# A change to a kernel

A Trainium2 kernel in raw Bass. Each change is traced through the code before it is run; then its result is given, and at the end why.

## The inputs

From the reference program:

~~~python
kernel_name = 'mk_flamingo_gated_d1_seqx_r4_d9c9ec'
~~~

The reference program's inputs, by name, type and shape:

~~~text
x: float32 [4, 512, 512]
ctx_1024: float32 [4, 512, 256]
g_xattn: float32 [1]
g_ffn: float32 [1]
L0_xattn_Wq: float32 [128, 256]
L0_xattn_bq: float32 [128]
L0_xattn_Wk: float32 [128, 256]
L0_xattn_bk: float32 [128]
L0_ffn_Wr: float32 [64, 512]
L0_ffn_router_bias: float32 [64]
L0_ffn_affinity: float32 [64, 4]
L0_ffn_te_W1: float32 [256, 512]
L0_ffn_te_b1: float32 [256]
L0_ffn_te_W2: float32 [4, 256]
L0_ffn_te_b2: float32 [4]
L0_ffn_Wg: float32 [64, 512, 128]
L0_ffn_Wu: float32 [64, 512, 128]
L0_ffn_Wd: float32 [64, 128, 512]
L0_ffn_Sg: float32 [2, 512, 512]
L0_ffn_Su: float32 [2, 512, 512]
L0_ffn_Sd: float32 [2, 512, 512]
~~~

## The kernel

This version passes the check below.

~~~python
import numpy as np
import concourse.bass as bass
from concourse import mybir
from contextlib import ExitStack
B, T, D, C, DK = 4, 512, 512, 256, 128
E, F, KTOP, ND, NSH = 64, 128, 4, 4, 2
NT = B * T // 128
NTILE = E + 63
PAR = {}
def _layout():
    at = 0
    for name, w in (("wq", 256), ("wk", 256), ("bqk", 2), ("g", 2), ("eps", 1), ("ident", 128), ("rb", 64), ("wr", 256),
                    ("te1", 1024), ("tb1", 2), ("te2", 8), ("tb2", 4), ("aff", 256), ("iota", 64),
                    ("iota128", 64), ("mean", 1), ("half", 128), ("tri", 128), ("one", 128)):
        PAR[name] = (at, at + w)
        at += w
    return at
PARW = _layout()
PAR1 = PAR["ident"][1]
PRE, EVERY, DYN = 6, 4, 32
class Queues:
    def __init__(self, nc, ctx):
        self.nc, self.ctx = nc, ctx
        self.lists = {e: [] for e in ("pe", "act", "dve", "pool", "sp")}
        self.sems, self.count = {}, {}
    def sem(self, name):
        if name not in self.sems:
            self.sems[name] = self.ctx.enter_context(self.nc.semaphore(name))
            self.count[name] = 0
        return self.sems[name]
    def add(self, engine, f, waits=(), sig=None, by=1):
        waits = [w for w in waits if w is not None]
        out = None
        sem = None
        if sig is not None:
            sem = self.sem(sig)
            self.count[sig] += by
            out = (sig, self.count[sig])
        self.lists[engine].append(("op", f, waits, sem, by))
        return out
    def dma(self, engine, f, waits, sig):
        return self.add(engine, f, waits, sig, 16)
    def begin_if(self, engines, i):
        for e in engines:
            self.lists[e].append(("if", i))
    def end_if(self, engines):
        for e in engines:
            self.lists[e].append(("endif",))
    def play(self, name, eng, cond):
        todo = self.lists[name]
        seen = {}
        def run(at, local):
            while at < len(todo):
                item = todo[at]
                if item[0] == "op":
                    _, f, waits, sem, by = item
                    for s, v in waits:
                        if max(seen.get(s, 0), local.get(s, 0)) < v:
                            eng.wait_ge(self.sems[s], v)
                            local[s] = v
                    ins = f(eng)
                    if sem is not None:
                        ins.then_inc(sem, by)
                    at += 1
                elif item[0] == "if":
                    with eng.If(cond(eng, item[1])):
                        at = run(at + 1, dict(local))
                else:
                    return at + 1
            return at
        run(0, seen)
class Ring:
    def __init__(self, bufs):
        self.bufs, self.free, self.n = bufs, [()] * len(bufs), 0
    def take(self):
        i = self.n % len(self.bufs)
        self.n += 1
        return i, self.bufs[i], self.free[i]
    def give(self, i, *readers):
        self.free[i] = readers
def build(nc, x, ctxT, par, wsh, wex, tok, out):
    fp32, i32 = mybir.dt.float32, mybir.dt.int32
    u32 = mybir.dt.uint32
    ALU, ACT, AX = mybir.AluOpType, mybir.ActivationFunctionType, mybir.AxisListType
    ctx = ExitStack()
    with ctx:
        q = Queues(nc, ctx)
        add, dma = q.add, q.dma
        def sb(name, shape, dt=fp32):
            return ctx.enter_context(nc.sbuf_tensor(name, shape, dt))
        NW, NG, NYS = 5, 3, 3
        P_ = sb("par_sb", [128, PARW])
        def p(name, a=0, b=None):
            lo, hi = PAR[name]
            return P_[:, lo + a:(hi if b is None else lo + b)]
        acc = sb("acc", [128, NT, D])
        xTm = sb("xTm", [128, B - 1, 4, T])
        hsm = sb("hsm", [128, 6, 512])
        shw = sb("shw", [128, NSH, 3, 4, 512])
        wall = sb("wall", [128, NW * 1536])
        W = [wall[:, 1536 * i:1536 * i + 1536] for i in range(NW)]
        xgall = sb("xgall", [128, NG * D])
        xg = [xgall[:, D * i:D * i + D] for i in range(NG)]
        work = sb("work", [128, 10 * 1024 // 4 * 4])
        small = sb("small", [128, 96])
        tokid = sb("tokid", [128, NT], i32)
        table = sb("table", [128, 128], i32)
        eid = sb("eid", [1, 66], i32)
        def cut(t, a, shape):
            n = int(np.prod(shape))
            v = t[:, a:a + n]
            if len(shape) == 2:
                v = v.rearrange("p (a b) -> p a b", a=shape[0])
            return v
        cx = [cut(work, 0, [2, 512]), cut(xgall, 0, [2, 512])]
        qs = cut(work, 1024, [512])
        ks = cut(work, 1536, [512])
        Am = [cut(work, 2048, [4, 512]), cut(wall, 0, [4, 512])]
        xn = [cut(work, 4096, [4, 512]), cut(wall, 2048, [4, 512])]
        AT = cut(work, 6144, [4, 512])
        xnT = cut(work, 8192, [4, 512])
        xT = [xTm[:, b, :, :] for b in range(B - 1)] + [xnT]
        hs = [hsm[:, n, :] for n in range(6)] + [cut(work, 6144 + 512 * n, [512]) for n in range(2)]
        ohk = cut(wall, 0, [NT, E])
        cmpv = cut(wall, 1024, [32, 64])[0:1]
        lg, lb, ex, tmp = (cut(wall, 4096 + 256 * n, [4, E]) for n in range(4))
        Msum = cut(wall, 5120, [NT, E])
        Run = cut(wall, 6144, [NT, E])
        cnt = cut(wall, 7168, [8, E])
        slotd = cut(work, 2048, [NT, E])
        xgT = [cut(work, 0 + 512 * i, [4, 128]) for i in range(2)]
        sg = [cut(work, 1024 + 128 * i, [128]) for i in range(2)]
        hh = [cut(work, 1280 + 128 * i, [128]) for i in range(2)]
        ysb = [cut(work, 1536 + 512 * i, [512]) for i in range(NYS)]
        yg = [cut(work, 3072 + 512 * i, [512]) for i in range(6)]
        bank = [ctx.enter_context(nc.psum_tensor(f"bank{i}", [128, 512], fp32)) for i in range(8)]
        xnd = nc.dram_tensor("xnd", (NT * 128, D), fp32)
        tabd = nc.dram_tensor("tabd", (128 * 128, 1), i32)
        yd = nc.dram_tensor("yd", (NTILE * 128, D), fp32)
        t_x, t_cx = {}, {}
        t_par = dma("act", lambda e: e.dma_start(P_[:, 0:PAR1], par[:, 0:PAR1]), (), "d_par")
        t_x, t_cx = {}, {}
        def load_x(b):
            t_x[b] = dma("sp", lambda e: e.dma_start(
                acc[:, 4 * b:4 * b + 4, :], x[b].rearrange("(c p) d -> p c d", p=128)), (), f"d_x{b}")
        def load_cx(b, waits):
            t_cx[b] = dma("sp", lambda e: e.dma_start(cx[b % 2], ctxT[b]), waits, f"d_cx{b % 2}")
        load_x(0)
        load_cx(0, ())
        load_cx(1, ())
        load_x(1)
        t_par2 = dma("sp", lambda e: e.dma_start(P_[:, PAR1:PARW], par[:, PAR1:PARW]), (), "d_par2")
        load_x(2)
        load_x(3)
        t_tok = dma("sp", lambda e: e.dma_start(tokid[:, :], tok), (), "d_tok")
        t_sh = [dma("sp", lambda e, i=i: e.dma_start(shw[:, i, :, :, :], wsh[i]), (), f"d_sh{i}") for i in range(NSH)]
        t_z = add("dve", lambda e: e.memset(table[:, :], 0), (), "zero")
        t_tab0 = dma("sp", lambda e: e.dma_start(
            tabd.ap().rearrange("(a b) o -> a (b o)", b=128), table[:, :]), [t_z], "d_tab0")
        t_zy = []
        def zero_overflow(waits):
            for n in range(4):
                t_zy.append(dma("sp", lambda e, n=n: e.dma_start(
                    yd.ap()[128 * E:, 128 * n:128 * n + 128].rearrange("(t p) d -> p t d", p=128),
                    table[:, :].bitcast(fp32).unsqueeze(1).to_broadcast([128, NTILE - E, 128])), waits, f"d_zy{n}"))
        t_tanh = add("act", lambda e: e.activation(small[:, 0:2], p("g"), ACT.Tanh), [t_par], "tanh")
        tg1, tg2 = small[:, 0:1], small[:, 1:2]
        banks = Ring(bank)
        def pe(f, waits=(), sig=None):
            return add("pe", f, waits, sig)
        def group(ms, waits, sig):
            t = None
            for n, (o, l, r, s0, s1) in enumerate(ms):
                t = pe(lambda e, o=o, l=l, r=r, s0=s0, s1=s1: e.matmul(o, l, r, start=s0, stop=s1),
                       waits if n == 0 else (), sig if n == len(ms) - 1 else None)
            return t
        def transposes(ms, waits, sig):
            t = None
            for n, (o, i) in enumerate(ms):
                t = pe(lambda e, o=o, i=i: e.transpose(o, i, p("ident")), waits if n == 0 else (),
                       sig if n == len(ms) - 1 else None)
            return t
        def evac(o, i, waits, sig):
            return add("act", lambda e: e.activation(o, i, ACT.Copy), waits, sig)
        stats = sb("stats", [128, 4, 6])
        mv = sb("mv", [128, 4, 2])
        rs = sb("rs", [128, 4])
        sd = sb("sd", [128, 4])
        mhalf = sb("mhalf", [128, 4])
        t_mh = add("pool", lambda e: e.memset(mhalf[:, :], -0.5), (), "mh")
        mx = sb("mx", [128, 4])
        nmx = sb("nmx", [128, 4])
        sm = sb("sm", [128, 4])
        ri = sb("ri", [128, 4])
        def layernorm(b, ready):
            done = []
            for c in range(4):
                src = acc[:, 4 * b + c, :]
                t = add("dve", lambda e, c=c, src=src: e.bn_stats(stats[:, c, :], src), [ready[c]], "ln")
                t = add("dve", lambda e, c=c: e.bn_aggr(mv[:, c, :], stats[:, c, :]), [t], "ln")
            t = add("pool", lambda e: e.tensor_scalar(sd[:, :], mv[:, :, 1], 1e-5, None, ALU.add), [t], "sd")
            t = add("pool", lambda e: e.tensor_tensor(rs[:, :], sd[:, :], mhalf[:, :], ALU.pow), [t, t_mh], "sd")
            for c in range(4):
                src = acc[:, 4 * b + c, :]
                done.append(add("dve", lambda e, c=c, src=src: e.tensor_scalar(
                    xn[b % 2][:, c, :], src, mv[:, c, 0:1], rs[:, c:c + 1], ALU.subtract, ALU.mult),
                    [t, *(st["xn_free", b % 2] if c == 0 else ())], "ln"))
            return done
        st = {"xnT_free": (), "qk_free": None, "xT": {}, "xnd": []}
        for n in range(2):
            st["xn_free", n] = st["at_free", n] = ()
        def scores(b):
            z = b % 2
            i0, pq, f0 = banks.take()
            tq = group([(pq[:, :], p("wq", 128 * c, 128 * c + 128), cx[z][:, c, :], c == 0, c == 1) for c in range(2)],
                       [t_par, t_cx[b], *f0], "qk")
            i1, pk, f1 = banks.take()
            tk = group([(pk[:, :], p("wk", 128 * c, 128 * c + 128), cx[z][:, c, :], c == 0, c == 1) for c in range(2)],
                       [*f1], "qk")
            st["cx_free", z] = tk
            if b + 2 < B:
                load_cx(b + 2, [tk])
            tq = add("act", lambda e: e.activation(qs, pq[:, :], ACT.Identity, bias=p("bqk", 0, 1)),
                     [tq, st["qk_free"]], "qs")
            tk = add("act", lambda e: e.activation(ks, pk[:, :], ACT.Identity, bias=p("bqk", 1, 2)),
                     [tk, st["qk_free"]], "ks")
            banks.give(i0, tq)
            banks.give(i1, tk)
            te = []
            for m in range(4):
                i, pb, f = banks.take()
                t = group([(pb[:, :], qs[:, 128 * m:128 * m + 128], ks, True, True)], [tq, tk, *f], "en")
                st["qk_free"] = t
                t1 = add("dve", lambda e, m=m, pb=pb: e.reduce_max(mx[:, m:m + 1], pb[:, :], AX.X), [t], "mx")
                t1 = add("dve", lambda e, m=m: e.tensor_scalar(nmx[:, m:m + 1], mx[:, m:m + 1], -1.0, None, ALU.mult),
                         [t1, st.get(("exp", m))], "mx")
                t2 = add("act", lambda e, m=m, pb=pb: e.activation(
                    Am[z][:, m, :], pb[:, :], ACT.Exp, bias=nmx[:, m:m + 1], accum_out=sm[:, m:m + 1]),
                    [t1, *(st["at_free", z] if m == 0 else ())], "exp")
                st[("exp", m)] = t2
                banks.give(i, t2)
                t3 = add("dve", lambda e, m=m: e.reciprocal(ri[:, m:m + 1], sm[:, m:m + 1]), [t2], "at")
                t3 = add("dve", lambda e, m=m: e.tensor_scalar(Am[z][:, m, :], Am[z][:, m, :], ri[:, m:m + 1], None,
                                                               ALU.mult), [t3], "at")
                te.append(t3)
            st["te", b] = te
        def norm1(b):
            st["ln", b] = layernorm(b, [t_x[b]] * 4)
        def turned(b):
            z = b % 2
            txT = []
            for n in range(4):
                i, pb, f = banks.take()
                t = transposes([(pb[:, 128 * c:128 * c + 128], xn[z][:, c, 128 * n:128 * n + 128]) for c in range(4)],
                               [*st["ln", b], *f], "tr")
                st["xn_free", z] = (t,)
                t = evac(xnT[:, n, :], pb[:, :], [t, *st["xnT_free"]], "xnT")
                banks.give(i, t)
                txT.append(t)
            tAT = []
            for n in range(4):
                i, pb, f = banks.take()
                t = transposes([(pb[:, 128 * m:128 * m + 128], Am[z][:, m, 128 * n:128 * n + 128]) for m in range(4)],
                               [*st["te", b], *f], "tr")
                st["at_free", z] = (t,)
                t = evac(AT[:, n, :], pb[:, :], [t, *st["xnT_free"]], "AT")
                banks.give(i, t)
                tAT.append(t)
            st["tT", b] = [*txT, *tAT]
        def mixed(b):
            tx = []
            for c in range(4):
                i, pb, f = banks.take()
                t = group([(pb[:, :], xnT[:, n, 128 * c:128 * c + 128], AT[:, n, :], n == 0, n == 3)
                           for n in range(4)], [*st["tT", b], *f], "xm")
                st["xnT_free"] = (t,)
                a = acc[:, 4 * b + c, :]
                t = add("dve", lambda e, a=a, pb=pb: e.scalar_tensor_tensor(a, pb[:, :], tg1, a, ALU.mult, ALU.add),
                        [t, t_tanh], "x1")
                banks.give(i, t)
                tx.append(t)
            st[("x1", b)] = tx
        def second_norm(b):
            z = b % 2
            ln = layernorm(b, st[("x1", b)])
            t = dma("sp", lambda e: e.dma_start(
                xnd.ap()[512 * b:512 * b + 512, :].rearrange("(c p) d -> p c d", p=128), xn[z]), ln, f"d_xn{b}")
            st["xnd"].append(t)
            st["store", b] = t
            st["ln2", b] = ln
            if b == 0:
                zero_overflow([t])
        def second_turn(b):
            z = b % 2
            ln, t = st["ln2", b], st["store", b]
            out_t = []
            for c in range(4):
                i, pb, f = banks.take()
                tp = transposes([(pb[:, 128 * k:128 * k + 128], xn[z][:, c, k:512:4]) for k in range(4)],
                                [*ln, *f], "tr")
                tt = evac(xT[b][:, :, 128 * c:128 * c + 128], pb[:, :].rearrange("p (k t) -> p k t", k=4), [tp, *(st["xnT_free"] if b == B - 1 else ())], "xT")
                banks.give(i, tt)
                out_t.append(tt)
            st["xn_free", z] = (tp, t)
            tm = add("dve", lambda e: e.tensor_reduce(small[:, 4 + 4 * b:8 + 4 * b], xT[b], AX.X, ALU.add),
                     out_t, "xms")
            tm2 = add("dve", lambda e: e.tensor_scalar(small[:, 4 + 4 * b:8 + 4 * b], small[:, 4 + 4 * b:8 + 4 * b],
                                                       1.0 / T, None, ALU.mult), [tm], "xms")
            st["xT"][b] = out_t
            st[("xm", b)] = tm2
        def task_hidden(b):
            i, pb, f = banks.take()
            te1 = p("te1").rearrange("p (k j) -> p k j", k=4)
            t = group([(pb[:, j:j + 1], te1[:, k, 128 * j:128 * j + 128], small[:, 4 + 4 * b + k:5 + 4 * b + k],
                        k == 0, k == 3) for j in range(2) for k in range(4)], [st[("xm", b)], t_par2, *f], "h1")
            for j in range(2):
                t1 = add("act", lambda e, j=j: e.activation(small[:, 20 + 2 * b + j:21 + 2 * b + j], pb[:, j:j + 1],
                                                            ACT.Gelu, bias=p("tb1", j, j + 1)), [t], "gelu")
            banks.give(i, t1)
            st[("h1", b)] = t1
        row = sb("row", [1, 4, 80])
        def task_dist(b):
            i, pb, f = banks.take()
            te2 = p("te2").rearrange("p (j n) -> p j n", j=2)
            t = group([(pb[0:1, 0:4], small[:, 20 + 2 * b + j:21 + 2 * b + j], te2[:, j, :], j == 0, j == 1)
                       for j in range(2)], [st[("h1", b)], *f], "l2")
            r = row[:, b, :]
            t = add("dve", lambda e: e.tensor_tensor(r[:, 0:4], pb[0:1, 0:4], p("tb2")[0:1, :], ALU.add), [t], "td")
            banks.give(i, t)
            t = add("dve", lambda e: e.reduce_max(r[:, 8:9], r[:, 0:4], AX.X), [t], "td")
            t = add("dve", lambda e: e.tensor_scalar(r[:, 9:10], r[:, 8:9], -1.0, None, ALU.mult), [t], "td")
            t = add("act", lambda e: e.activation(r[:, 4:8], r[:, 0:4], ACT.Exp, bias=r[:, 9:10],
                                                  accum_out=r[:, 10:11]), [t], "tde")
            t = add("dve", lambda e: e.reciprocal(r[:, 11:12], r[:, 10:11]), [t], "td")
            t = add("dve", lambda e: e.tensor_scalar(r[:, 12:16], r[:, 4:8], r[:, 11:12], None, ALU.mult), [t], "td")
            d = r[:, 16:80]
            aff = p("aff").rearrange("p (n e) -> p n e", n=4)
            t = add("dve", lambda e: e.tensor_scalar(d, aff[0:1, 0, :], r[:, 12:13], None, ALU.mult), [t], "td")
            for n in range(1, 4):
                t = add("dve", lambda e, n=n: e.scalar_tensor_tensor(d, aff[0:1, n, :], r[:, 12 + n:13 + n], d,
                                                                     ALU.mult, ALU.add), [t], "td")
            st[("dom", b)] = t
        v8 = sb("v8", [128, 4, 8])
        i8 = sb("i8", [128, 4, 8], u32)
        i8f = sb("i8f", [128, NT, 8])
        rmx = sb("rmx", [128, 4])
        Zs = sb("Zs", [128, NT])
        Es = sb("Es", [128, 4, NT])
        def bc(ap, shape):
            return ap.to_broadcast(shape)
        def router(b):
            i, pb, f = banks.take()
            wr = p("wr").rearrange("p (k e) -> p k e", k=4)
            ms = []
            for c in range(4):
                o = pb[:, 64 * c:64 * c + 64]
                ms += [(o, xT[b][:, k, 128 * c:128 * c + 128], wr[:, k, :], k == 0, False) for k in range(4)]
                ms += [(o, p("half")[0:1, :], row[:, b, 16:80], False, True)]
            t = group(ms, [*st["xT"][b], st[("dom", b)], *f], "lg")
            t = add("dve", lambda e: e.tensor_copy(lg[:, :, :], pb[:, 0:256].rearrange("p (c e) -> p c e", c=4)),
                    [t, st.get("exr"), st.get(("M", b - 1))], "rt")
            banks.give(i, t)
            t0 = add("dve", lambda e: e.tensor_tensor(lb[:, :, :], lg[:, :, :],
                                                     bc(p("rb").unsqueeze(1), [128, 4, E]), ALU.add), [t], "rt")
            t = add("dve", lambda e: e.tensor_reduce(rmx[:, :], lg[:, :, :], AX.X, ALU.max), [t], "rt")
            t = add("dve", lambda e: e.tensor_tensor(tmp[:, :, :], lg[:, :, :],
                                                     bc(rmx[:, :].unsqueeze(2), [128, 4, E]), ALU.subtract),
                    [t], "rt")
            tex = add("act", lambda e: e.activation(ex[:, :, :], tmp[:, :, :], ACT.Exp), [t], "rexp")
            for c in range(4):
                t = add("dve", lambda e, c=c: e.max(v8[:, c, :], lb[:, c, :]), [t0], "rt")
                t = add("dve", lambda e, c=c: e.max_index(i8[:, c, :], v8[:, c, :], lb[:, c, :]), [t], "rt")
            tx = t
            t = add("dve", lambda e: e.tensor_copy(i8f[:, 4 * b:4 * b + 4, :], i8[:, :, :]), [t], "rt")
            td = add("dve", lambda e: e.tensor_reduce(Zs[:, 4 * b:4 * b + 4], ex[:, :, :], AX.X, ALU.add), [tex], "rt")
            M = Msum[:, 4 * b:4 * b + 4, :]
            tr, ad = {}, {}
            for k in range(4):
                o = (M, lg, lb, lg)[k]
                to = add("dve", lambda e, k=k, o=o: e.tensor_tensor(
                    o, bc(p("iota").unsqueeze(1), [128, 4, E]), bc(i8f[:, 4 * b:4 * b + 4, k:k + 1], [128, 4, E]),
                    ALU.is_equal), [t0 if k == 0 else None, t, tx, td, ad.get(1) if k == 3 else None], "rt")
                tt = add("pool", lambda e, o=o: e.tensor_tensor(tmp, o, ex, ALU.mult), [to, tex, tr.get(k - 1)], "rp")
                ad[k] = tt if k == 0 else add("pool", lambda e, o=o: e.tensor_tensor(M, M, o, ALU.add), [tt], "rp")
                tr[k] = add("dve", lambda e, k=k: e.tensor_reduce(Es[:, k, 4 * b:4 * b + 4], tmp, AX.X, ALU.add),
                            [tt], "rt")
            t = ad[3]
            st[("M", b)] = t
            st["exr"] = tr[3]
            for c in range(4):
                j = 4 * b + c
                if j == 0:
                    t = add("pool", lambda e: e.memset(Run[:, 0, :], 0.0), (), "rp")
                else:
                    t = add("pool", lambda e, j=j: e.tensor_tensor(Run[:, j, :], Run[:, j - 1, :], Msum[:, j - 1, :],
                                                                  ALU.add), [t], "rp")
            st[("R", b)] = t
        slot = cut(work, 0, [4, NT])
        sloti = sb("sloti", [128, 4, NT], i32)
        addr = sb("addr", [128, 4, NT], i32)
        ai = work[:, 64:128].bitcast(i32).rearrange("p (a b) -> p a b", a=4)
        cni = cnt[:, 6:8, :].bitcast(i32)
        wts = sb("wts", [128, 4, NT])
        wz = cut(work, 128, [4, NT])
        def dispatch():
            i2, pc, f2 = banks.take()
            tc = group([(pc[:, 0:64], p("one"), Run[:, NT - 1, :], True, False),
                        (pc[:, 0:64], p("one"), Msum[:, NT - 1, :], False, True)],
                       [st[("R", B - 1)], st[("M", B - 1)], *f2], "pos")
            ps = []
            for half in range(2):
                i, pb, f = banks.take()
                ms = []
                for j in range(8 * half, 8 * half + 8):
                    o = pb[:, 64 * (j % 8):64 * (j % 8) + 64]
                    ms += [(o, p("tri"), Msum[:, j, :], True, False), (o, p("one"), Run[:, j, :], False, True)]
                ps.append((i, pb, group(ms, [*f], "pos")))
            piece()
            st["pos"] = ps[1][2]
            t = add("dve", lambda e: e.tensor_scalar(cni[:, 0, :], pc[:, 0:64], -1.0, None, ALU.add), [tc], "dp")
            banks.give(i2, t)
            t = add("dve", lambda e: e.tensor_scalar(cni[:, 1, :], cni[:, 0, :], 7, None, ALU.arith_shift_right),
                    [t], "dp")
            t = add("dve", lambda e: e.tensor_scalar(cnt[:, 0, :], cni[:, 1, :], 0.0, None, ALU.max), [t], "dp")
            src, step = 0, 1
            while step < 64:
                dst = 1 if src != 1 else 2
                add("dve", lambda e, s=src, d=dst, n=step: e.tensor_copy(cnt[:, d, 0:n], cnt[:, s, 0:n]), [t], "dp")
                t = add("dve", lambda e, s=src, d=dst, n=step: e.tensor_tensor(
                    cnt[:, d, n:64], cnt[:, s, n:64], cnt[:, s, 0:64 - n], ALU.add), [t], "dp")
                src, step = dst, 2 * step
            incl = src
            t1 = add("dve", lambda e: e.tensor_tensor(cnt[:, 3, :], cnt[:, incl, :], cnt[:, 0, :], ALU.subtract),
                     [t], "dp")
            t1 = add("dve", lambda e: e.tensor_scalar(cnt[:, 4, :], cnt[:, 3, :], 63.0, 128.0, ALU.add, ALU.mult),
                     [t1], "dp")
            t1 = add("dve", lambda e: e.tensor_tensor(cnt[:, 5, :], cnt[:, 4, :], p("iota128"), ALU.subtract),
                     [t1], "dp")
            for half, (i, pb, tp) in enumerate(ps):
                v = pb[:, :].rearrange("p (j e) -> p j e", j=8)
                o = slotd[:, 8 * half:8 * half + 8, :]
                t2 = add("dve", lambda e, o=o, v=v: e.tensor_scalar(o, v, 128.0, None, ALU.is_ge), [tp, t1, *st["at_free", 0]],
                         "dp")
                t2 = add("dve", lambda e, o=o: e.tensor_tensor(o, o, bc(cnt[:, 5:6, :], [128, 8, E]), ALU.mult),
                         [t2], "dp")
                t2 = add("dve", lambda e, o=o, v=v: e.tensor_tensor(o, o, v, ALU.add), [t2], "dp")
                banks.give(i, t2)
                t2 = add("dve", lambda e, o=o: e.tensor_tensor(o, o, bc(p("iota128").unsqueeze(1), [128, 8, E]),
                                                               ALU.add), [t2], "dp")
            tsc = []
            piece()
            for k in range(4):
                t3 = add("dve", lambda e, k=k: e.tensor_tensor(
                    ohk, bc(p("iota").unsqueeze(1), [128, NT, E]), bc(i8f[:, :, k:k + 1], [128, NT, E]),
                    ALU.is_equal), [t2, *st["at_free", 1]] if k == 0 else [t3], "dp")
                t3 = add("dve", lambda e: e.tensor_tensor(ohk, ohk, slotd, ALU.mult), [t3], "dp")
                t3 = add("dve", lambda e, k=k: e.tensor_reduce(slot[:, k, :], ohk, AX.X, ALU.add),
                         [t3], "dp")
                t4 = add("dve", lambda e, k=k: e.tensor_copy(sloti[:, k, :], slot[:, k, :]), [t3], "dp")
                ta = add("dve", lambda e, k=k: e.tensor_scalar(ai[:, k, :], sloti[:, k, :], 127, 7, ALU.bitwise_and,
                                                               ALU.logical_shift_left), [t4], "dp")
                tb = add("dve", lambda e, k=k: e.tensor_scalar(addr[:, k, :], sloti[:, k, :], 7, None,
                                                               ALU.logical_shift_right), [t4], "dp")
                tb = add("dve", lambda e, k=k: e.tensor_tensor(addr[:, k, :], addr[:, k, :], ai[:, k, :],
                                                               ALU.bitwise_or), [ta, tb], "dp")
                for j in range(NT):
                    tsc.append(dma("pool", lambda e, j=j, k=k: e.indirect_dma_start(
                        tabd.ap()[:, :], bass.IndirectOffsetOnAxis(ap=addr[:, k, j:j + 1], axis=0),
                        tokid[:, j:j + 1], None), [tb, t_tab0, t_tok], "d_sc"))
                piece()
            st["slots"] = t4
            st["table"] = dma("pool", lambda e: e.dma_start(
                table[:, :], tabd.ap().rearrange("(a b) o -> a (b o)", b=128)), [tsc[-1]], "d_tab")
            for half in range(2):
                a = 32 * half
                t5 = add("dve", lambda e, a=a: e.tensor_tensor(
                    cmpv, bc(cnt[0:1, incl:incl + 1, :], [1, 32, 64]),
                    bc(p("iota", a, a + 32)[0:1, :].unsqueeze(2), [1, 32, 64]), ALU.is_le),
                    [t, *(st["xn_free", 1] if half == 0 else (t5,))], "dp")
                t5 = add("dve", lambda e, a=a: e.tensor_reduce(row[:, 0, a:a + 32], cmpv, AX.X, ALU.add), [t5], "dp")
            add("dve", lambda e: e.tensor_copy(eid[:, 64:65], cnt[0:1, incl, 63:64]), [t5], "dp")
            st["eid"] = add("dve", lambda e: e.tensor_scalar(eid[:, 0:64], row[:, 0, 0:64], 63.0, None, ALU.min),
                            [t5], "dp")
            piece()
            t6 = add("dve", lambda e: e.reciprocal(wz[:, 0, :], Zs[:, :]), [st["exr"]], "dw")
            for k in range(4):
                t6 = add("dve", lambda e, k=k: e.tensor_tensor(wts[:, k, :], Es[:, k, :], wz[:, 0, :], ALU.mult),
                         [t6], "dw")
            t6 = add("dve", lambda e: e.tensor_tensor(wz[:, 1, :], wts[:, 0, :], wts[:, 1, :], ALU.add), [t6], "dw")
            t6 = add("dve", lambda e: e.tensor_tensor(wz[:, 1, :], wz[:, 1, :], wts[:, 2, :], ALU.add), [t6], "dw")
            t6 = add("dve", lambda e: e.tensor_tensor(wz[:, 1, :], wz[:, 1, :], wts[:, 3, :], ALU.add), [t6], "dw")
            t6 = add("dve", lambda e: e.tensor_scalar(wz[:, 1, :], wz[:, 1, :], 1e-8, None, ALU.add), [t6], "dw")
            t6 = add("dve", lambda e: e.reciprocal(wz[:, 2, :], wz[:, 1, :]), [t6], "dw")
            t6 = add("dve", lambda e: e.tensor_scalar(wz[:, 2, :], wz[:, 2, :], tg2, None, ALU.mult),
                     [t6, t_tanh], "dw")
            for k in range(4):
                t6 = add("dve", lambda e, k=k: e.tensor_tensor(wts[:, k, :], wts[:, k, :], wz[:, 2, :], ALU.mult),
                         [t6], "dw")
            st["wts"] = t6
        shared = {"banks": banks, "free_h": {}, "h": {}, "n": 0}
        def up_piece(b, s, c):
            R = shared["banks"]
            i0, pg, f0 = R.take()
            i1, pu, f1 = R.take()
            hc = slice(128 * c, 128 * c + 128)
            w0 = [*st["xT"][b], t_sh[s]]
            tg_ = group([(pg[:, :], shw[:, s, 0, k, hc], xT[b][:, k, :], k == 0, k == 3) for k in range(4)],
                        [*w0, *f0], "sh")
            tu = group([(pu[:, :], shw[:, s, 1, k, hc], xT[b][:, k, :], k == 0, k == 3) for k in range(4)],
                       [*f1], "sh")
            n = 4 * s + c
            ts = add("act", lambda e: e.activation(hs[n], pg[:, :], ACT.Silu),
                     [tg_, *shared["free_h"].get(n, st["xnT_free"] if n > 5 else ())], "silu")
            R.give(i0, ts)
            th = add("dve", lambda e: e.tensor_tensor(hs[n], hs[n], pu[:, :], ALU.mult), [ts, tu], "hs")
            R.give(i1, th)
            shared["h"][n] = th
        def down_piece(b, tc):
            R = shared["banks"]
            i, pb, f = R.take()
            t = group([(pb[:, :], hs[n][:, 128 * tc:128 * tc + 128], shw[:, n // 4, 2, n % 4, :], n == 0, n == 7)
                       for n in range(8)], [*shared["h"].values(), *f], "sh")
            if tc == 3:
                shared["free_h"] = {n: (t,) for n in range(8)}
            a = acc[:, 4 * b + tc, :]
            t = add("dve", lambda e: e.scalar_tensor_tensor(a, pb[:, :], tg2, a, ALU.mult, ALU.add),
                    [t, t_tanh, *st[("x1", b)]], "shacc")
            R.give(i, t)
            st[("shacc", 4 * b + tc)] = t
        pieces = []
        for b in range(B):
            pieces += [lambda b=b, s=s, c=c: up_piece(b, s, c) for s in range(NSH) for c in range(4)]
            pieces += [lambda b=b, tc=tc: down_piece(b, tc) for tc in range(4)]
        def piece(n=1):
            for _ in range(n):
                if pieces:
                    pieces.pop(0)()
        norm1(0)
        scores(0)
        turned(0)
        for b in range(B):
            if b + 1 < B:
                scores(b + 1)
            if b:
                second_turn(b - 1)
                piece()
            if b + 1 < B:
                norm1(b + 1)
            mixed(b)
            if b > 1:
                router(b - 2)
            if b:
                task_hidden(b - 1)
            if b + 1 < B:
                turned(b + 1)
            second_norm(b)
            if b:
                task_dist(b - 1)
                piece()
        second_turn(3)
        router(2)
        task_hidden(3)
        piece()
        task_dist(3)
        router(3)
        piece()
        dispatch()
        piece(PRE)
        ENG = ("pe", "act", "dve", "pool", "sp")
        last = {}
        for i, r in enumerate(banks.free):
            last[i] = r
        sbanks = Ring([bank[0], bank[1]])
        sbanks.free = [last[0], last[1]]
        shared["banks"] = sbanks
        xtb = Ring([bank[2], bank[3]])
        gub = Ring([bank[4], bank[5]])
        yb = Ring([bank[6], bank[7]])
        for r, a in ((xtb, 2), (gub, 4), (yb, 6)):
            r.free = [last[a], last[a + 1]]
        stage_free = [*st["xn_free", 0], *st["xn_free", 1], st["slots"], st["eid"], st["wts"], t_cx[B - 1]]
        tT, tG, tY, tW, tX, tEx, tEy, tYd = {}, {}, {}, {}, {}, {}, {}, {}
        tS, tH = {}, {}
        def load_weights(t):
            w = W[t % NW]
            waits = [tY.get(t - NW), *((st["slots"], *stage_free) if t < NW else ())]
            if t < E:
                tW[t] = dma("sp", lambda e: e.dma_start(w, wex[t]), waits, f"d_w{t % NW}")
            else:
                def f(e):
                    r = e.value_load(eid[0:1, t - E:t - E + 1], min_val=0, max_val=E - 1)
                    return e.dma_start(w, wex[bass.ds(r, 1), :, :].rearrange("o p n -> (o p) n"))
                tW[t] = dma("sp", f, [*waits, st["eid"]], f"d_w{t % NW}")
        def gather(t):
            tX[t] = dma("pool", lambda e: e.indirect_dma_start(
                xg[t % NG][:, :], None, xnd.ap()[:, :], bass.IndirectOffsetOnAxis(ap=table[:, t:t + 1], axis=0)),
                [st["table"], *st["xnd"], tT.get(t - NG), *(stage_free if t < NG else ())], f"d_g{t % NG}")
        def turn_tile(t):
            i, pb, f = xtb.take()
            g = xg[t % NG]
            tT[t] = transposes([(pb[:, 128 * k:128 * k + 128], g[:, k:512:4]) for k in range(4)],
                               [tX[t], *f], "eT")
            o = xgT[t % 2]
            tEx[t] = add("act", lambda e: e.activation(o, pb[:, :].rearrange("p (k t) -> p k t", k=4), ACT.Copy),
                         [tT[t], tG.get(t - 2), *(stage_free if t < 2 else ())], "eX")
            xtb.give(i, tEx[t])
        def up_tile(t):
            i, pb, f = gub.take()
            w, xx = W[t % NW], xgT[t % 2]
            tG[t] = group([(pb[:, 128 * m:128 * m + 128], w[:, 512 * m + 128 * k:512 * m + 128 * k + 128], xx[:, k, :],
                            k == 0, k == 3) for m in range(2) for k in range(4)], [tW[t], tEx[t], *f], "eG")
            s, h = sg[t % 2], hh[t % 2]
            tS[t] = add("act", lambda e: e.activation(s, pb[:, 0:128], ACT.Silu), [tG[t], tH.get(t - 2), *(stage_free if t < 2 else ())], "eS")
            tH[t] = add("dve", lambda e: e.tensor_tensor(h, s, pb[:, 128:256], ALU.mult), [tS[t], tY.get(t - 2)],
                        "eH")
            gub.give(i, tH[t])
        def down_tile(t):
            i, pb, f = yb.take()
            w = W[t % NW]
            tY[t] = group([(pb[:, :], hh[t % 2], w[:, 1024:1536], True, True)], [tH[t], *f], "eY")
            o = ysb[t % NYS]
            tEy[t] = add("dve", lambda e: e.tensor_copy(o, pb[:, :]), [tY[t], tYd.get(t - NYS),
                                                                         *(stage_free if t < 2 else ())], "eE")
            yb.give(i, tEy[t])
            tYd[t] = dma("sp", lambda e: e.dma_start(yd.ap()[128 * t:128 * t + 128, :], o), [tEy[t], *(t_zy if t == E else ())],
                         f"d_y{t % NYS}")
        for t in range(NW - 1):
            load_weights(t)
        for t in range(NG):
            gather(t)
        turn_tile(0)
        conds = {}
        def cond(eng, i):
            if id(eng) not in conds:
                conds[id(eng)] = eng.value_load(eid[0:1, 64:65], min_val=0, max_val=63)
            n = conds[id(eng)]
            return n == i[1] if isinstance(i, tuple) else n > i - 1
        def iteration(i):
            if i + 1 < NTILE:
                turn_tile(i + 1)
            if i < NTILE:
                up_tile(i)
            if 1 <= i and i - 2 + NW < NTILE:
                load_weights(i - 2 + NW)
            if i + NG < NTILE:
                gather(i + NG)
        for i in range(NTILE + 1):
            dyn = i > E
            if dyn and (i - E) % EVERY == 1 and i < E + DYN:
                piece()
            if i == E:
                for e in ENG:
                    q.add(e, lambda eng: conds.setdefault(id(eng), eng.value_load(
                        eid[0:1, 64:65], min_val=0, max_val=63)), [st["eid"]])
            if dyn:
                q.begin_if(ENG, i - E)
            iteration(i)
            if not dyn and i % EVERY == 3:
                piece()
            if i >= 1:
                down_tile(i - 1)
            if i == E:
                q.add("sp", lambda e: None, [tYd[i - 3]])
            if i >= E:
                q.add("sp", lambda e: None, [tYd[i - 2]])
            if dyn:
                q.end_if(ENG)
            if i >= E:
                q.begin_if(("sp",), ("eq", i - E))
                q.add("sp", lambda e: None, [tYd[i - 1]])
                q.end_if(("sp",))
        t_all = add("sp", lambda e: e.nop(), (), "yall")
        ra = add("act", lambda e: e.activation(small[:, 80:81], small[:, 0:1], ACT.Copy), (), "endA")
        rv = add("dve", lambda e: e.tensor_copy(small[:, 81:82], small[:, 0:1]), (), "endV")
        fb = Ring(bank)
        fb.free = [*sbanks.free] + [(ra, rv)] * 6
        shared["banks"] = fb
        ygr = Ring(yg)
        tg_ = {}
        def fetch(j, k):
            i, g, f = ygr.take()
            t = dma("pool", lambda e: e.indirect_dma_start(
                g, None, yd.ap()[:, :], bass.IndirectOffsetOnAxis(ap=sloti[:, k, j:j + 1], axis=0)),
                [t_all, *f], f"d_yg{i}")
            tg_[(j, k)] = (i, g, t)
        def combine(j):
            for k in range(4):
                i, g, t = tg_[(j, k)]
                a = acc[:, j, :]
                t = add("dve", lambda e, a=a, g=g, k=k: e.scalar_tensor_tensor(a, g, wts[:, k, j:j + 1], a, ALU.mult,
                                                                                ALU.add),
                        [t, st["wts"], st[("shacc", j)] if k == 0 else last_c[0]], "comb")
                last_c[0] = t
                ygr.give(i, t)
            st[("comb", j)] = last_c[0]
        last_c = [None]
        NPOST = len(pieces) - 2
        outs = []
        def store(j):
            outs.append(dma("sp", lambda e: e.dma_start(out[j // 4, 128 * (j % 4):128 * (j % 4) + 128, :],
                                                        acc[:, j, :]), [st[("comb", j)]], "d_out"))
        piece(2)
        for j in range(NT):
            for k in range(4):
                fetch(j, k)
            combine(j)
            store(j)
            if j < 11:
                piece(round((j + 1) * NPOST / 11) - round(j * NPOST / 11))
        assert not pieces
        q.add("sp", lambda e: None, [outs[-1]])
        block = ctx.enter_context(nc.Block())
        @block.sync
        def _(e):
            q.play("sp", e, cond)
        @block.gpsimd
        def _(e):
            q.play("pool", e, cond)
        @block.scalar
        def _(e):
            q.play("act", e, cond)
        @block.vector
        def _(e):
            q.play("dve", e, cond)
        @block.tensor
        def _(e):
            q.play("pe", e, cond)
def kernel(**inputs):
    import concourse.bacc as _bacc
    from concourse.bass_utils import run_bass_kernel_spmd as _run
    a = {k: np.asarray(v) for k, v in inputs.items()}
    f = np.float32
    par = np.zeros((128, PARW), f)
    def put(name, v):
        lo, hi = PAR[name]
        par[:, lo:hi] = np.broadcast_to(v, (128, hi - lo))
    def rows(m, k):
        return m.reshape(k, 128, -1).transpose(1, 0, 2).reshape(128, -1)
    put("wq", rows(a["L0_xattn_Wq"].T, 2))
    put("wk", rows(a["L0_xattn_Wk"].T, 2))
    put("bqk", np.stack([a["L0_xattn_bq"], a["L0_xattn_bk"]], 1))
    put("g", np.array([a["g_xattn"][0], a["g_ffn"][0]])[None])
    put("ident", np.eye(128, dtype=f))
    put("rb", a["L0_ffn_router_bias"][None])
    put("wr", a["L0_ffn_Wr"].T.reshape(128, 256))
    put("te1", a["L0_ffn_te_W1"].T.reshape(128, 1024))
    put("tb1", a["L0_ffn_te_b1"].reshape(2, 128).T)
    put("te2", rows(a["L0_ffn_te_W2"].T, 2))
    put("tb2", a["L0_ffn_te_b2"][None])
    put("aff", a["L0_ffn_affinity"].T.reshape(1, 256))
    put("iota", np.arange(64, dtype=f)[None])
    put("iota128", 128 * np.arange(64, dtype=f)[None])
    put("mean", np.full((1, 1), 1 / 512, f))
    put("half", np.full((1, 128), 0.5, f))
    put("tri", np.triu(np.ones((128, 128), f), 1))
    put("one", np.ones((1, 128), f))
    put("eps", np.full((1, 1), 1e-5, f))
    ctxT = np.ascontiguousarray(a["ctx_1024"].transpose(0, 2, 1).reshape(4, 2, 128, 512).transpose(0, 2, 1, 3))
    Sg, Su, Sd = a["L0_ffn_Sg"], a["L0_ffn_Su"], a["L0_ffn_Sd"]
    wsh = np.ascontiguousarray(np.stack([Sg.reshape(2, 128, 4, 512), Su.reshape(2, 128, 4, 512),
                                         Sd.reshape(2, 4, 128, 512).transpose(0, 2, 1, 3)], 2))
    wex = np.concatenate([a["L0_ffn_Wg"].reshape(64, 128, 512), a["L0_ffn_Wu"].reshape(64, 128, 512),
                          a["L0_ffn_Wd"]], 2)
    tok = np.ascontiguousarray((np.arange(128)[:, None] + 128 * np.arange(NT)[None]).astype(np.int32))
    arrays = {"x_in": np.ascontiguousarray(a["x"]), "ctx_in": ctxT, "par_in": par, "wsh_in": wsh, "wex_in": wex,
              "tok_in": tok}
    nc = _bacc.Bacc("TRN2", target_bir_lowering=False, num_devices=1)
    args = [nc.dram_tensor(n, v.shape, mybir.dt.from_np(v.dtype), kind="ExternalInput").ap()
            for n, v in arrays.items()]
    o = nc.dram_tensor("out_0", (B, T, D), mybir.dt.float32, kind="ExternalOutput").ap()
    build(nc, *args, o)
    r = _run(nc, [arrays], core_ids=[0])
    return r.results[0]["out_0"]
~~~

## The check

Each version is built for the chip and then run in the instruction-level simulator with its race detector on. The run must end, and the outputs must be finite and agree with the reference within bounds. A version can fail by a data race, a semaphore race, a deadlock, NaN or inf, wrong values, a read of memory that it has not written, or a refusal by the build. The simulator fills memory that was never written with NaN and refuses most reads of bytes that still belong to an earlier tile.

## Change 1, to the kernel above

~~~diff
--- before.py
+++ after.py
@@ -17,7 +17,7 @@
     return at
 PARW = _layout()
 PAR1 = PAR["ident"][1]
-PRE, EVERY, DYN = 6, 4, 32
+PRE, EVERY, DYN = 3, 4, 32
 class Queues:
     def __init__(self, nc, ctx):
         self.nc, self.ctx = nc, ctx
@@ -350,14 +350,15 @@
             return ap.to_broadcast(shape)
         def router(b):
             i, pb, f = banks.take()
-            wr = p("wr").rearrange("p (k e) -> p k e", k=4)
+            w0 = PAR["wr"][0]
             ms = []
             for c in range(4):
-                o = pb[:, 64 * c:64 * c + 64]
-                ms += [(o, xT[b][:, k, 128 * c:128 * c + 128], wr[:, k, :], k == 0, False) for k in range(4)]
-                ms += [(o, p("half")[0:1, :], row[:, b, 16:80], False, True)]
+                o = pb[:, 96 * c:96 * c + 96]
+                ms += [(o, xT[b][:, k, 128 * c:128 * c + 128], P_[:, w0 + 64 * k:w0 + 64 * k + 96], k == 0, False)
+                       for k in range(4)]
+                ms += [(o[:, 0:64], p("half")[0:1, :], row[:, b, 16:80], False, True)]
             t = group(ms, [*st["xT"][b], st[("dom", b)], *f], "lg")
-            t = add("dve", lambda e: e.tensor_copy(lg[:, :, :], pb[:, 0:256].rearrange("p (c e) -> p c e", c=4)),
+            t = add("dve", lambda e: e.tensor_copy(lg[:, :, :], pb[:, 0:384].rearrange("p (c e) -> p c e", c=4)[:, :, 0:64]),
                     [t, st.get("exr"), st.get(("M", b - 1))], "rt")
             banks.give(i, t)
             t0 = add("dve", lambda e: e.tensor_tensor(lb[:, :, :], lg[:, :, :],
@@ -370,23 +371,17 @@
             for c in range(4):
                 t = add("dve", lambda e, c=c: e.max(v8[:, c, :], lb[:, c, :]), [t0], "rt")
                 t = add("dve", lambda e, c=c: e.max_index(i8[:, c, :], v8[:, c, :], lb[:, c, :]), [t], "rt")
-            tx = t
             t = add("dve", lambda e: e.tensor_copy(i8f[:, 4 * b:4 * b + 4, :], i8[:, :, :]), [t], "rt")
-            td = add("dve", lambda e: e.tensor_reduce(Zs[:, 4 * b:4 * b + 4], ex[:, :, :], AX.X, ALU.add), [tex], "rt")
+            st["tex"] = tex
             M = Msum[:, 4 * b:4 * b + 4, :]
-            tr, ad = {}, {}
             for k in range(4):
-                o = (M, lg, lb, lg)[k]
-                to = add("dve", lambda e, k=k, o=o: e.tensor_tensor(
+                o = M if k == 0 else lg
+                t = add("dve", lambda e, k=k, o=o: e.tensor_tensor(
                     o, bc(p("iota").unsqueeze(1), [128, 4, E]), bc(i8f[:, 4 * b:4 * b + 4, k:k + 1], [128, 4, E]),
-                    ALU.is_equal), [t0 if k == 0 else None, t, tx, td, ad.get(1) if k == 3 else None], "rt")
-                tt = add("pool", lambda e, o=o: e.tensor_tensor(tmp, o, ex, ALU.mult), [to, tex, tr.get(k - 1)], "rp")
-                ad[k] = tt if k == 0 else add("pool", lambda e, o=o: e.tensor_tensor(M, M, o, ALU.add), [tt], "rp")
-                tr[k] = add("dve", lambda e, k=k: e.tensor_reduce(Es[:, k, 4 * b:4 * b + 4], tmp, AX.X, ALU.add),
-                            [tt], "rt")
-            t = ad[3]
+                    ALU.is_equal), [t], "rt")
+                if k:
+                    t = add("dve", lambda e: e.tensor_tensor(M, M, lg, ALU.add), [t], "rt")
             st[("M", b)] = t
-            st["exr"] = tr[3]
             for c in range(4):
                 j = 4 * b + c
                 if j == 0:
@@ -395,6 +390,16 @@
                     t = add("pool", lambda e, j=j: e.tensor_tensor(Run[:, j, :], Run[:, j - 1, :], Msum[:, j - 1, :],
                                                                   ALU.add), [t], "rp")
             st[("R", b)] = t
+        def chosen(b):
+            td = add("dve", lambda e: e.tensor_reduce(Zs[:, 4 * b:4 * b + 4], ex, AX.X, ALU.add), [st["tex"]], "rt")
+            for k in range(4):
+                t = add("dve", lambda e, k=k: e.tensor_tensor(
+                    lg, bc(p("iota").unsqueeze(1), [128, 4, E]), bc(i8f[:, 4 * b:4 * b + 4, k:k + 1], [128, 4, E]),
+                    ALU.is_equal), [td], "rt")
+                t = add("dve", lambda e: e.tensor_tensor(tmp, lg, ex, ALU.mult), [t], "rt")
+                td = add("dve", lambda e, k=k: e.tensor_reduce(Es[:, k, 4 * b:4 * b + 4], tmp, AX.X, ALU.add),
+                         [t], "rt")
+            st["exr"] = td
         slot = cut(work, 0, [4, NT])
         sloti = sb("sloti", [128, 4, NT], i32)
         addr = sb("addr", [128, 4, NT], i32)
@@ -410,11 +415,9 @@
             ps = []
             for half in range(2):
                 i, pb, f = banks.take()
-                ms = []
-                for j in range(8 * half, 8 * half + 8):
-                    o = pb[:, 64 * (j % 8):64 * (j % 8) + 64]
-                    ms += [(o, p("tri"), Msum[:, j, :], True, False), (o, p("one"), Run[:, j, :], False, True)]
-                ps.append((i, pb, group(ms, [*f], "pos")))
+                h = slice(8 * half, 8 * half + 8)
+                ps.append((i, pb, group([(pb[:, :], p("tri"), Msum[:, h, :], True, False),
+                                         (pb[:, :], p("one"), Run[:, h, :], False, True)], [*f], "pos")))
             piece()
             st["pos"] = ps[1][2]
             t = add("dve", lambda e: e.tensor_scalar(cni[:, 0, :], pc[:, 0:64], -1.0, None, ALU.add), [tc], "dp")
@@ -481,8 +484,9 @@
             add("dve", lambda e: e.tensor_copy(eid[:, 64:65], cnt[0:1, incl, 63:64]), [t5], "dp")
             st["eid"] = add("dve", lambda e: e.tensor_scalar(eid[:, 0:64], row[:, 0, 0:64], 63.0, None, ALU.min),
                             [t5], "dp")
+            chosen(B - 1)
             piece()
-            t6 = add("dve", lambda e: e.reciprocal(wz[:, 0, :], Zs[:, :]), [st["exr"]], "dw")
+            t6 = add("dve", lambda e: e.reciprocal(wz[:, 0, :], Zs[:, :]), [st["exr"], st["slots"]], "dw")
             for k in range(4):
                 t6 = add("dve", lambda e, k=k: e.tensor_tensor(wts[:, k, :], Es[:, k, :], wz[:, 0, :], ALU.mult),
                          [t6], "dw")
@@ -549,6 +553,7 @@
             mixed(b)
             if b > 1:
                 router(b - 2)
+                chosen(b - 2)
             if b:
                 task_hidden(b - 1)
             if b + 1 < B:
@@ -558,10 +563,11 @@
                 task_dist(b - 1)
                 piece()
         second_turn(3)
+        task_hidden(3)
         router(2)
-        task_hidden(3)
+        chosen(2)
+        task_dist(3)
         piece()
-        task_dist(3)
         router(3)
         piece()
         dispatch()
~~~

### Trace

1. Hunks in order.
   - `PRE` goes from 6 to 3, so fewer shared-expert pieces run directly after `dispatch()`.
   - The router matmul takes 96-column moving slices of `P_` and writes `pb[:, 96*c:96*c+96]`. The copy into `lg` picks 64 of each 96.
   - The router's `k` loop moves from a DVE/Pool split to DVE alone. It builds only `Msum`, through `lg`. The `Zs` reduce, the `Es` work and `st["exr"]` leave.
   - `chosen(b)` is new: DVE only, writing `Zs`, `lg`, `tmp`, `Es` and `st["exr"]`.
   - The `pos` matmuls in `dispatch` become two 512-column matmuls per bank.
   - `chosen(B - 1)` goes before the weights, whose first reciprocal also waits on `st["slots"]`.
   - `chosen(b - 2)` and `chosen(2)` follow their routers; `task_hidden(3)` and `task_dist(3)` move.

2. `PRE`. There are 4*(8+4) = 48 pieces. `piece` pops only while some remain. After `piece(2)`, the rounded increments for j = 0..10 sum to `NPOST = len(pieces) - 2`, whatever remains. The assert still holds.

3. Does the 96-wide slice leave its buffer? At k=3 the slice is w0+192..w0+288, which takes 32 columns of `te1`, the next entry of `PAR`. All lie after `PAR1`, so `d_par2` writes them. PE waited on `t_par2` in `task_hidden(0)` at b=1, ahead of `router(0)` at b=2 on the same queue. The bytes are written and the wait is on the reading engine.

4. PSUM of that group. c=3 ends at column 384 of 512, inside one 2 KiB bank. Each c starts with `k == 0`, which clears the bank's written bits, but the earlier c already has all five of its matmuls. As the Trainium skill says of PSUM, the clear touches bits and not data, so finished sums stay. The last matmul adds to columns 0:64 only. Columns 64:96 hold extra products and `[:, :, 0:64]` drops them. Values of `lg` agree with the old ones.

5. The router's DVE chain. `t` is the `i8f` copy. k=0 writes `M`; k=1 writes `lg` after waiting on `t`, then `M += lg`; k=2 and k=3 repeat. Every step waits for the one before, and "rt" is incremented by DVE alone, so earlier readers of `lg` (the max, the `lb` add, the subtraction) are covered. `tmp`, still read by ACT's Exp, is untouched here. `st[("M", b)]` is now an "rt" token of DVE, whereas `ad[3]` was an "rp" token of Pool.

6. Who consumes `Msum` next? The printed lines after it are:
   `if j == 0: t = add("pool", lambda e: e.memset(Run[:, 0, :], 0.0), (), "rp")`
   and otherwise `e.tensor_tensor(Run[:, j, :], Run[:, j - 1, :], Msum[:, j - 1, :], ALU.add), [t], "rp"`.
   By hand for b=0: at c=0, `t` is overwritten by the memset's token, rp = 1, and the memset has empty waits. At c=1 the add waits rp >= 1 and reads `Msum[:, 0, :]`. At c=2 it waits rp >= 2 and reads `Msum[:, 1, :]`; c=3 waits rp >= 3 and reads `Msum[:, 2, :]`. None of these waits names "rt".

7. Was that order supplied before? Formerly the last writes of `M` were Pool adds on "rp", counted before the memset's increment, and the first of them waited on the DVE result. The memset's token then stood above `ad[3]`, so waiting on it covered `Msum`. The diff removes exactly those Pool instructions and their waits on `to`. After it, `Msum` is written by DVE alone.

8. Does some earlier Pool wait order it anyway? Pool's queue before `router(0)` at b=2 holds the `mhalf` memset and the `sd` pairs of the layernorms, the last from `norm1(3)`. Those wait on "ln" tokens of DVE instructions queued ahead of `mixed(2)`'s updates and of `router(0)`'s DVE work. When they pass, DVE still has four `x1` updates, the `lg` copy, the max steps and the index steps before the first write of `M`. `play` inserts only listed waits, so nothing holds Pool back.
   Pool therefore can reach the three adds while DVE is far from writing `Msum[:, 0:4, :]`. `Msum` is `wall` columns 5120..6144; `Am[1]` and `xn[1]` cover 0..4096 and the `lg` family 4096..5120, so those bytes were also never written. The read conflicts with DVE's writes with no ordering either way.

9. Other router trips. At b=1, j=4 takes `t = st[("M", 1)]`, an "rt" wait on Pool. That also covers M(0), but it comes after the bad reads. b=2 and b=3 are ordered the same way. Only j = 1, 2, 3 are exposed, and their values propagate to every later `Run`.

10. `chosen`. `td` waits `st["tex"]`, so ACT has finished reading `tmp` and writing `ex`. Each is_equal waits on the previous reduce. `exr` is the last reduce, and the next router's `lg` copy waits for it. For b=3 it runs in `dispatch`, and `lg`, `ex` and `tmp` at 4096..5120 are not touched by `ohk` (0..1024) or `cmpv` (1024..3072). Expert loads wait on `st["wts"]`, which follows `exr`. Closed.

11. `pos` matmuls. `Msum[:, h, :]` is 8*64 = 512 contiguous columns, one bank, start on the first and add on the second. `dispatch` waits on `st[("R", B-1)]` and `st[("M", B-1)]` in its first group, on PE, before these. The added `st["slots"]` wait precedes the `wz` writes on the same engine. The moved task functions read `st[("xm", 3)]` and `st[("h1", 3)]`, both set earlier in the new order; `task_dist(3)` still precedes `router(3)`.

12. Weighing. The one fault found is Pool's unguarded read of `Msum[:, 0:3, :]` against DVE's writes, in `router(0)`. It is missing on every schedule. The bytes are also unwritten at that moment, so NaN would follow in `Run` and the slots, but the unordered access pair is the root and the race detector should meet it. Forecast: a data race.

Verdict before the run: it fails with a data race (chance of passing: 4 in 100).

### Result

The version read memory that it had not written, or went out of bounds.

~~~text
RuntimeError: Attempt to read data for sbuf tensor wall (id: 11) accessed memory that's uninitialized
~~~

## Trying a fix

Steps 6 to 8 found it: `wall` (id 11) holds `Msum`, which Pool likely reads unwritten. The `Run` memset must wait on `t`. Step 9 missed a sibling: at j = 12 the "rt" token no longer covers Pool's previous `Run` write, so `("R", b - 1)` must join.

~~~diff
--- before.py
+++ after.py
@@ -386,8 +386,8 @@
                 j = 4 * b + c
                 if j == 0:
-                    t = add("pool", lambda e: e.memset(Run[:, 0, :], 0.0), (), "rp")
+                    t = add("pool", lambda e: e.memset(Run[:, 0, :], 0.0), [t], "rp")
                 else:
                     t = add("pool", lambda e, j=j: e.tensor_tensor(Run[:, j, :], Run[:, j - 1, :], Msum[:, j - 1, :],
-                                                                  ALU.add), [t], "rp")
+                                                                  ALU.add), [t, st.get(("R", b - 1))], "rp")
             st[("R", b)] = t
         def chosen(b):
~~~

Pool now passes the memset only after DVE has finished `M` for b=0, so the adds at j = 1, 2, 3 read written and ordered bytes. The first add of each later b also waits for the previous `Run` block. Both tokens come from work queued earlier, so no cycle arises. What remains is a second fault hidden behind the early stop, such as the 96-column groups whose stopping matmul writes only columns 0:64, or the rewritten `dispatch`. Chance of passing: 85 in 100.

The patched version passed the check.

The pass confirms that holding Pool at the memset cures the refused read, on the simulator only, not on a chip. The DVE-only `M` stays. "must wait on `t`" is too strong: the add at j = 1 could carry that wait. The memset touches no `Msum`, so its overlap with DVE's work is given up. "must join" is unproven, as no run tested `st.get(("R", b - 1))` alone.

## Why change 1 failed

The Trainium skill's overview states that engines run in parallel and are ordered only through semaphores, so a wait on the empty-wait memset's "rp" token says nothing of DVE's "rt". In the first kernel the same empty-wait memset was safe because `M` was last written by Pool on "rp", behind `[to, ...]`. On a chip the missing "rt" wait could let Pool read stale bytes (not run).

The trace in hindsight. Steps 6 to 8 found the cause. Step 12 went wrong by ranking "the root and the race detector should meet it" above the unwritten read that step 8 had itself established: "those bytes were also never written". The stated check refuses a read of unwritten memory, and Pool's read came before DVE's first write, so the conflicting write had not happened. Step 12's "NaN would follow in `Run` and the slots" did not come about either: the read itself was refused.

Step 9's "Only j = 1, 2, 3 are exposed" holds for `Msum` but overlooks `Run`, where j = 12 lost the "rp" wait that `ad[3]` gave. The patched version restores it. All these operands span the same partitions, so each core reads what it wrote itself; whether the checker would object without that wait was not run.

Step 8 leaves out the four normalising steps of `norm1(3)` on DVE, which only strengthens it.

To carry over. When the writer of a buffer moves to another engine, check that each later reader is ordered after the new writer, by its own wait or by an earlier one on its queue, and that whatever else the old token covered is still ordered. Look hard where another instruction's token replaces the writer's, as the empty-wait memset's does here. If the reader does arrive before the first write ever in the simulated run, expect the unwritten-read refusal before a race report.
